# A change to a kernel

A Trainium2 kernel in raw Bass. Each change is traced through the code before it is run; then its result is given, and at the end why.

## The inputs

From the reference program:

~~~python
kernel_name = 'mk_seq_postln_d1_jaxref_r8_1211c7'
~~~

The reference program's inputs, by name, type and shape:

~~~text
L0_attn_hidden_states: float32 [2, 1024, 256]
L0_attn_Wqkv: float32 [8192, 256]
L0_attn_Wz: float32 [4096, 256]
L0_attn_Wb: float32 [32, 256]
L0_attn_Wa: float32 [32, 256]
L0_attn_conv_w: float32 [8192, 4]
L0_attn_dt_bias: float32 [32]
L0_attn_A_log: float32 [32]
L0_attn_norm_w: float32 [128]
L0_attn_Wout: float32 [256, 4096]
L0_ffn_weight: float32 [256, 256]
L0_ffn_scale_weight: float32 [256]
L0_ffn_bias: float32 [256]
~~~

## The kernel

This version passes the check below.

~~~python
from contextlib import ExitStack
import numpy as np
import concourse.bass as bass
from concourse import mybir
from concourse.alu_op_type import AluOpType as ALU
F32 = mybir.dt.float32
ACT = mybir.ActivationFunctionType
P = 128
HID = 256
KT = HID // P
NB = 2
NV = 2
U = NB * NV
KH = 16
NVH = KH * NV
SEQ = 1024
NC = SEQ // P
ITEMS = KH * NC
AHEAD = 3
TAPS = 4
WIN = P + TAPS - 1
NX = NC + AHEAD
RING = 4
BLK = 16
NBLK = P // BLK
LANES = NBLK * U
TILES = 6
WCOLS = TILES * KT * P
WSLOT = WCOLS + 4 * TAPS
NSC = 5
L2_EPS = 1e-6
RMS_EPS = 1e-6
LN_EPS = 1e-5
C_ID, C_LE, C_GT, C_ONE, C_OFF, C_LOW, C_END = (
    0, P, 2 * P, 3 * P, 4 * P, 5 * P, 5 * P + BLK * BLK)
def build(nc, xwin, xtok, wall, wab, dtb, alog, normw, wout, fw, fscale, fbias, const, out):
    ctx = ExitStack()
    with ctx:
        def sb(name, shape, dt=F32):
            return ctx.enter_context(nc.sbuf_tensor(name, shape, dt))
        def sem(name):
            return ctx.enter_context(nc.semaphore(name))
        xw = sb("xw", [P, NX, KT, NB, WIN])
        wh = sb("wh", [P, WSLOT])
        wo = sb("wo", [P, KH + 1, NV, HID])
        cst = sb("cst", [P, C_END])
        sc = sb("sc", [P, ITEMS + AHEAD, NSC, U])
        acc = sb("acc", [P, NC, NB, HID])
        nw = sb("nw", [P, 1])
        state = sb("state", [P, NB, NV, P])
        ident, le, gt = cst[:, C_ID:C_ID + P], cst[:, C_LE:C_LE + P], cst[:, C_GT:C_GT + P]
        ones, off = cst[:, C_ONE:C_ONE + P], cst[:, C_OFF:C_OFF + P]
        kq = sb("kq", [P, RING, NB, 2, P])
        zs = sb("zs", [P, RING, U, P])
        vt = sb("vt", [P, RING, U, P])
        kd = sb("kd", [P, RING, U, P])
        mp = sb("mp", [P, RING, U, 2, P])
        si = sb("si", [P, RING, NSC, U])
        tq = sb("tq", [P, RING, 4])
        moff = sb("moff", [P, 2, U, P])
        tu = sb("tu", [P, 2, 2, U, P])
        ufin = sb("ufin", [P, U, P])
        early = mp[:].rearrange("p r u n i -> p (r u n i)")
        tt, ta, tb, la, ea, eb = (early[:, 512 * n:512 * (n + 1)].rearrange("p (m h) -> p m h", h=NVH) for n in range(6))
        gall = early[:, 3072:3584].rearrange("p (m u) -> p m u", u=U)
        nega = early[:, 3584:3584 + NVH]
        rows = sb("rows", [P, 2 * NVH])
        wabs = sb("wabs", [P, KT, 2 * NVH])
        ckq = sb("ckq", [P, NB, 2, P])
        cv = sb("cv", [P, NB, NV, P])
        vch = sb("vch", [P, NB, NV, P])
        gle = sb("gle", [P, U, P])
        dec = sb("dec", [P, U, P])
        junk = sb("junk", [P, 8, P])
        ss = sb("ss", [P, 4])
        rec = sb("rec", [P, 4])
        bp = sb("bp", [P, U])
        wk = sb("wk", [P, U])
        nk = sb("nk", [P, NB])
        half = sb("half", [P, U])
        mhalf = sb("mhalf", [P, U])
        n1, n1t, n2 = (sb(n, [P, U, P]) for n in ("n1", "n1t", "n2"))
        v1, v2 = sb("v1", [P, U, P]), sb("v2", [P, U, P])
        lanes = sb("lanes", [LANES, BLK, BLK])
        tl = sb("tl", [LANES, 2, BLK, BLK])
        step_ = BLK * P + BLK
        m_flat = nc.dram_tensor("m_rows", (U * NBLK * step_,), F32).ap()
        m_rows = m_flat.rearrange("(u x) -> u x", u=U)[:, 0:P * P].rearrange("u (r i) -> r u i", i=P)
        m_diagonal = m_flat.rearrange("(l x) -> l x", x=step_)[:, 0:BLK * P].rearrange(
            "l (a i) -> l a i", a=BLK)[:, :, 0:BLK]
        from_lanes = nc.dram_tensor("from_lanes", (NBLK, 2, U, BLK, BLK), F32).ap()
        prod = sb("prod", [LANES, BLK * BLK])
        dl = sb("dl", [P, U, P])
        ys = sb("ys", [P, U, P])
        os_ = sb("os", [P, U, P])
        og = sb("og", [P, U, P])
        eq = sb("eq", [P, NB])
        sso, var, rstd = sb("sso", [P, U]), sb("var", [P, U]), sb("rstd", [P, U])
        ps = [ctx.enter_context(nc.psum_tensor(f"bank{i}", [P, 512], F32)) for i in range(8)]
        def bank(g, a=None, b=None):
            v = ps[g % 8][:]
            if a is None:
                return v
            return v[:, 0:a * b].rearrange("p (a b) -> p a b", a=a)
        in_x, in_w, in_c, in_wo = sem("in_x"), sem("in_w"), sem("in_c"), sem("in_wo")
        in_acc, lanes_in, lanes_via, blocks_out, blocks_via, outs = (
            sem(n) for n in "in_acc lanes_in lanes_via blocks_out blocks_via outs".split())
        (p_k, p_q, p_v0, p_v1, p_z, p_ks, p_qs, p_n, p_nt, p_n2, p_v1m, p_v2m, p_v3m, p_v4m, p_y, p_py,
         p_up, p_qkt, p_vt, p_d, p_kk, p_ot, p_wo) = (sem("pe_" + n) for n in (
            "k q v0 v1 z ks qs n nt n2 inv1 inv2 inv3 inv4 y py up qkt vt d kk ot wo").split())
        a_tap, a_thz, a_thkq, a_thv, a_n, a_nt, a_n2, a_o1, a_y, a_ss, a_sso, a_dec = (
            sem("act_" + n) for n in "tap thz thkq thv n nt n2 o1 y ss sso dec".split())
        (d_cvk, d_cvq, d_cv0, d_cv1, d_kq, d_v, d_z, d_dl, d_nt, d_v1, d_v2, d_v3, d_u, d_o, d_s, d_tq, d_rec, d_bp,
         d_wk, d_kd, d_vt, d_mp, d_var, d_on, d_og, d_acc, d_eq, d_si) = (sem("dve_" + n) for n in (
            "cvk cvq cv0 cv1 kq v z dl nt v1 v2 v3 u o s tq rec bp wk kd vt mp var on og acc eq si").split())
        d_tap = [sem(f"dve_tap_{n}") for n in ("k", "q", "v0", "v1")]
        g_le, g_off, g_pm, g_blk, g_nk, g_rstd, g_step = (
            sem("pool_" + n) for n in "le off p blk nk rstd step".split())
        pre, pre_a, pre_d, pre_p = sem("pre"), sem("pre_act"), sem("pre_dve"), sem("pre_pe")
        def wait(eng, s, value):
            if isinstance(value, int) and value <= 0:
                return
            eng.wait_ge(s, value)
        def bc(ap, at, n):
            v = ap.unsqueeze(at)
            shape = list(v.shape)
            shape[at] = n
            return v.broadcast_to(shape)
        def by_batch(ap):
            return ap.rearrange("p (b v) -> p b v", b=NB)
        def slots(eng, body):
            for t in range(-AHEAD, 0):
                body(t, t % RING, t + AHEAD, None)
            with eng.Fori(0, KH) as kh:
                with eng.Fori(0, NC // RING) as lap:
                    for r in range(RING):
                        body(kh * NC + lap * RING + r, r, lap * RING + r + AHEAD, (kh, lap))
        over = xw[:].rearrange("p a b c d -> p (a b c d)")
        wfo = sb("wfo", [P, KT, HID])
        wfi = sb("wfi", [P, KT, HID])
        fsc = sb("fsc", [P, KT])
        brow = sb("brow", [P, HID])
        yt = [kq[:, n].rearrange("p b n i -> p (b n) i") for n in range(RING)]
        stats = sb("stats", [P, NC * NB, 6])
        mv = sb("mv", [P, NC * NB, 2])
        lrs = sb("lrs", [P, NC * NB])
        nhalf = sb("nhalf", [P, NC * NB])
        f_in, f_w, f_wt, f_wc, f_b, f_h, f_st, f_mv, f_eps, f_rs, f_y, f_t, f_tc, f_o = (
            sem("last_" + n) for n in "in w wt wc b h st mv eps rs y t tc o".split())
        block = ctx.enter_context(nc.Block())
        @block.sync
        def _(sp):
            sp.dma_start(xw[:], xwin).then_inc(in_x, 16)
            sp.dma_start(cst[:], const).then_inc(in_c, 16)
            sp.dma_start(wabs[:], wab).then_inc(in_c, 16)
            sp.dma_start(rows[:, 0:NVH], dtb.broadcast_to([P, NVH])).then_inc(in_c, 16)
            sp.dma_start(rows[:, NVH:2 * NVH], alog.broadcast_to([P, NVH])).then_inc(in_c, 16)
            sp.dma_start(nw[:], normw).then_inc(in_c, 16)
            sp.dma_start(wh[:], wall[0]).then_inc(in_w, 16)
            sp.dma_start(wo[:], wout).then_inc(in_wo, 16)
            sp.dma_start(wfo[:], fw).then_inc(f_in, 16)
            sp.dma_start(fsc[:], fscale).then_inc(f_in, 16)
            sp.dma_start(brow[:], fbias.broadcast_to([P, HID])).then_inc(f_in, 16)
            sp.dma_start(acc[:, 1:NC], xtok[:, 0:NC - 1]).then_inc(in_acc, 16)
            sp.dma_start(acc[:, 0], xtok[:, NC - 1]).then_inc(in_acc, 16)
            registers = []
            count_step = (4, 16, 1, 16 * NBLK, 16, 32, 1)
            def count_at(t):
                mb = t + 2
                return (4 * (mb + 1), 16 * mb, mb, 16 * NBLK * (mb - 1), 16 * (mb + 1), 32 * mb, t + 1)
            def body(t, r, cx, loop):
                steady = not isinstance(t, int)
                mb, rb, rt = t + 2, (r + 2) % RING, (r + 1) % 2
                if not steady:
                    counts = count_at(t)
                (mt_m, lanes_m, solved_m, placed_m, lanes_via_m, via_m, read_m) = registers if steady else counts
                back = steady or mb > 0
                if steady or mb >= 0:
                    wait(sp, d_mp, mt_m)
                    wait(sp, lanes_in, lanes_m)
                    sp.dma_start(m_rows, mp[:, rb, :, 0, :]).then_inc(lanes_via, 16)
                if back:
                    wait(sp, g_blk, solved_m)
                    wait(sp, blocks_out, placed_m)
                    for h in range(2):
                        sp.dma_start(from_lanes[:, h].rearrange("p u a b -> u p (a b)"),
                                     tl[:, h].rearrange("l a b -> l (a b)")).then_inc(blocks_via, 16)
                if steady or mb >= 0:
                    sp.wait_ge(lanes_via, lanes_via_m)
                    sp.dma_start(lanes[:], m_diagonal).then_inc(lanes_in, 16)
                if back:
                    sp.wait_ge(blocks_via, via_m)
                    wait(sp, d_acc, read_m)
                    for p in range(NBLK):
                        sp.dma_start(tu[BLK * p:BLK * (p + 1), rt, :, :, BLK * p:BLK * (p + 1)],
                                     from_lanes[p].rearrange("h u a b -> a (h u) b")).then_inc(blocks_out, 16)
                if steady:
                    for c, up in zip(registers, count_step):
                        sp.reg_add(c, c, up)
                elif t == -1:
                    for first_ in count_at(0):
                        registers.append(sp.alloc_register(f"count{len(registers)}"))
                        sp.reg_mov(registers[-1], first_)
            slots(sp, body)
            sp.wait_ge(lanes_in, 16 * (ITEMS + AHEAD - 1))
            sp.wait_ge(blocks_out, 16 * NBLK * (ITEMS + AHEAD - 2))
            for c in range(NC):
                sp.wait_ge(f_y, NC + c + 1)
                sp.dma_start(out[c], acc[:, (c + 1) % NC]).then_inc(outs, 16)
            sp.wait_ge(outs, 16 * NC)
        @block.tensor
        def _(pe):
            pe.wait_ge(in_x, 16)
            pe.wait_ge(in_c, 16 * 5)
            for cb in range(NC * NB):
                c, b = divmod(cb, NB)
                for k in range(KT):
                    last = nc.tensor.matmul(
                        ps[cb // 8][:, (cb % 8) * 64:(cb % 8 + 1) * 64], xw[:, c, k, b, TAPS - 1:WIN],
                        wabs[:, k, :], start=k == 0, stop=k == KT - 1)
            last.then_inc(pre_p, 1)
            pe.wait_ge(pre_d, 14)
            for n, tri in enumerate((le, gt, ones)):
                last = nc.tensor.matmul(ps[2 + n][:], tri, gall.rearrange("p a b -> p (a b)"), start=True, stop=True)
            last.then_inc(pre_p, 1)
            def body(t, r, cx, loop):
                steady = not isinstance(t, int)
                m1, m2, m3 = t + AHEAD, t + 1, t
                r1, r3 = (r + AHEAD) % RING, r
                e2 = (r + 1) % 2
                do2, do3 = steady or t + 1 >= 0, steady
                w = wh[:, 0:WCOLS].rearrange("p (n k c) -> p n k c", n=TILES, k=KT)
                def units(g, done, left, right):
                    for u in range(U):
                        last = nc.tensor.matmul(bank(g, U, P)[:, u], left(u), right(u), start=True, stop=True)
                    last.then_inc(done, 1)
                def project(g, n, done):
                    for k in range(KT):
                        last = nc.tensor.matmul(bank(g, NB, WIN), w[:, n, k, :], xw[:, cx, k, :, :],
                                                start=k == 0, stop=k == KT - 1)
                    last.then_inc(done, 1)
                def times_state(g, n, done):
                    for b in range(NB):
                        last = nc.tensor.matmul(bank(g, NB, 2 * P)[:, b], kq[:, r3, b, n, :],
                                                state[:, b].rearrange("p v d -> p (v d)"), start=True, stop=True)
                    last.then_inc(done, 1)
                if not steady:
                    wait(pe, a_dec, m1)
                if do3:
                    pe.wait_ge(a_nt, m3 + 1)
                    units(0, p_v1m, lambda u: n1[:, u], lambda u: tu[:, r3 % 2, 1, u])
                if steady and r == 1:
                    pe.wait_ge(in_w, loop[0] * 16 + loop[1] * 16 + 16)
                elif not steady and t == -AHEAD:
                    pe.wait_ge(in_w, 16)
                    pe.wait_ge(pre_a, 7)
                    pe.wait_ge(pre, 1)
                wait(pe, d_vt, m1)
                project(2, 0, p_k)
                wait(pe, d_mp, 4 * m1)
                project(4, 1, p_q)
                if do3:
                    pe.wait_ge(d_kd, m1)
                    pe.wait_ge(a_n2, m3 + 1)
                    pe.wait_ge(d_v1, m3 + 1)
                    units(1, p_v2m, lambda u: n2[:, u], lambda u: v1[:, u])
                    pe.wait_ge(d_on, m3 + 1)
                    times_state(5, 0, p_ks)
                    to_channels(m3)
                    pe.wait_ge(a_dec, m1)
                    pe.wait_ge(d_v2, m3 + 1)
                    units(3, p_v3m, lambda u: n2[:, u], lambda u: v2[:, u])
                    times_state(7, 1, p_qs)
                wait(pe, d_v2, m3 + 1)
                project(9, 2, p_v0)
                if do3:
                    pe.wait_ge(d_acc, m3 + 1)
                    pe.wait_ge(d_v3, m3 + 1)
                    units(6, p_v4m, lambda u: n2[:, u], lambda u: v2[:, u])
                pe.wait_ge(d_cvk, m1 + 1)
                project(10, 3, p_v1)
                pe.wait_ge(d_cvq, m1 + 1)
                zb = bank(12, U, P).rearrange("p (b v) i -> p v b i", b=NB)
                for v in range(NV):
                    for k in range(KT):
                        last = nc.tensor.matmul(zb[:, v], w[:, 4 + v, k, :], xw[:, cx, k, :, TAPS - 1:WIN],
                                                start=k == 0, stop=k == KT - 1)
                last.then_inc(p_z, 1)
                if do3:
                    pe.wait_ge(d_dl, 4 * (m3 + 1))
                    pe.wait_ge(d_u, m3 + 1)
                    units(11, p_y, lambda u: ufin[:, u], lambda u: dl[:, u])
                if do2:
                    pe.wait_ge(blocks_out, 16 * NBLK * (m2 + 1))
                    pe.wait_ge(g_off, m2 + 1)
                    units(13, p_n, lambda u: moff[:, e2, u], lambda u: tu[:, e2, 0, u])
                if do3:
                    pe.wait_ge(a_y, m3 + 1)
                    pe.wait_ge(g_pm, m3 + 1)
                    units(14, p_py, lambda u: mp[:, r3, u, 1, :], lambda u: ys[:, u])
                    pe.wait_ge(a_o1, 4 * (m3 + 1))
                    units(15, p_up, lambda u: kd[:, r3, u], lambda u: ys[:, u])
                if do2:
                    wait(pe, d_og, m3 + 1)
                    pe.wait_ge(a_n, m2 + 1)
                    for u in range(U):
                        last = nc.tensor.transpose(bank(16, U, P)[:, u], n1[:, u], ident)
                    last.then_inc(p_nt, 1)
                pe.wait_ge(d_cv0, m1 + 1)
                pe.wait_ge(d_kq, m1 + 1)
                for n in range(2 * NB):
                    last = nc.tensor.transpose(bank(17, 4, P)[:, n], kq[:, r1, n % NB, n // NB, :], ident)
                last.then_inc(p_qkt, 1)
                pe.wait_ge(d_v, m1 + 1)
                for u in range(U):
                    last = nc.tensor.transpose(bank(18, U, P)[:, u], vch[:, u // NV, u % NV, :], ident)
                last.then_inc(p_vt, 1)
                pe.wait_ge(g_le, m1 + 1)
                nc.tensor.matmul(bank(19), gt, gle[:].rearrange("p u i -> p (u i)"), start=True, stop=True).then_inc(p_d, 1)
                pe.wait_ge(d_z, m1 + 1)
                for b in range(NB):
                    last = nc.tensor.matmul(bank(20, NB, 2 * P)[:, b], kq[:, r1, b, 0, :],
                                            kq[:, r1, b].rearrange("p n i -> p (n i)"), start=True, stop=True)
                last.then_inc(p_kk, 1)
                if do2:
                    pe.wait_ge(a_n, m2 + 1)
                    pe.wait_ge(a_nt, m2 + 1)
                    units(21, p_n2, lambda u: n1t[:, u], lambda u: n1[:, u])
                if do3:
                    pe.wait_ge(d_o, m3 + 1)
                    out_project(m3, loop[0] + (1 if r else loop[1]))
            def to_channels(m):
                pe.wait_ge(d_on, m + 1)
                for u in range(U):
                    last = nc.tensor.transpose(bank(8, U, P)[:, u], os_[:, u], ident)
                last.then_inc(p_ot, 1)
            def out_project(m, head):
                pe.wait_ge(d_og, m + 1)
                for b in range(NB):
                    for v in range(NV):
                        last = nc.tensor.matmul(bank(22, NB, HID)[:, b], og[:, NV * b + v], wo[:, head, v, :],
                                                start=v == 0, stop=v == NV - 1)
                last.then_inc(p_wo, 1)
            pe.wait_ge(in_wo, 16)
            slots(pe, body)
            to_channels(ITEMS)
            pe.wait_ge(d_o, ITEMS)
            out_project(ITEMS, KH)
            pe.wait_ge(f_w, KT)
            pe.wait_ge(d_mp, 4 * (ITEMS + AHEAD))
            for k in range(KT):
                for o in range(KT):
                    last = nc.tensor.transpose(bank(4, 4, P)[:, KT * k + o], wfo[:, o, k * P:(k + 1) * P], ident)
            last.then_inc(f_wt, 1)
            def rows_to_channels(c):
                pe.wait_ge(f_y, c + 1)
                wait(pe, f_tc, c - 1)
                for b in range(NB):
                    for k in range(KT):
                        last = nc.tensor.transpose(bank(c % 2, 4, P)[:, KT * b + k],
                                                   acc[:, (c + 1) % NC, b, k * P:(k + 1) * P], ident)
                last.then_inc(f_t, 1)
            rows_to_channels(0)
            for c in range(NC):
                if c < NC - 1:
                    rows_to_channels(c + 1)
                pe.wait_ge(f_tc, c + 1)
                pe.wait_ge(f_wc, 1)
                wait(pe, f_h, c - 1)
                for b in range(NB):
                    for k in range(KT):
                        last = nc.tensor.matmul(bank(2 + c % 2, NB, HID)[:, b], yt[c % 2][:, KT * b + k], wfi[:, k],
                                                start=k == 0, stop=k == KT - 1)
                last.then_inc(f_o, 1)
        @block.scalar
        def _(act):
            act.wait_ge(pre_d, 3)
            nc.scalar.activation(ea, ta, ACT.Exp, scale=-1.0).then_inc(pre_a, 1)
            act.wait_ge(pre_a, 1)
            nc.scalar.activation(la, ea, ACT.Ln, bias=1.0).then_inc(pre_a, 1)
            nc.scalar.activation(eb, tb, ACT.Exp, scale=-1.0).then_inc(pre_a, 1)
            nc.scalar.activation(nega, rows[:, NVH:2 * NVH], ACT.Exp).then_inc(pre_a, 1)
            act.wait_ge(pre_p, 2)
            for n in range(3):
                nc.scalar.activation(sc[:, 0:ITEMS, 2 + n, :], ps[2 + n][:].rearrange("p (m u) -> p m u", u=U),
                                     ACT.Exp).then_inc(pre_a, 1)
            def body(t, r, cx, loop):
                steady = not isinstance(t, int)
                m1, m2, m3 = t + AHEAD, t + 1, t
                r1, r3 = (r + AHEAD) % RING, r
                do2, do3 = steady or t + 1 >= 0, steady
                taps = wh[:, WCOLS:WSLOT]
                def tap0(n, dst, g, s, before):
                    act.wait_ge(s, m1 + 1)
                    wait(act, before, m1)
                    nc.scalar.activation(dst, bank(g, NB, WIN)[:, :, 0:P], ACT.Copy,
                                         scale=taps[:, TAPS * n:TAPS * n + 1]).then_inc(a_tap, 1)
                def copy(dst, g, s, done, m, scale=1.0):
                    act.wait_ge(s, m + 1)
                    nc.scalar.activation(dst[:], bank(g, U, P), ACT.Copy, scale=scale).then_inc(done, 1)
                tap0(0, ckq[:, :, 0, :], 2, p_k, d_kq)
                tap0(1, ckq[:, :, 1, :], 4, p_q, d_kq)
                tap0(2, cv[:, :, 0, :], 9, p_v0, d_v)
                if do3:
                    act.wait_ge(p_ot, m3 + 1)
                    for u in range(U):
                        nc.scalar.activation(os_[:, u], bank(7, U, P)[:, u], ACT.Copy,
                                             scale=si[:, r3, 2, u:u + 1]).then_inc(a_o1, 1)
                tap0(3, cv[:, :, 1, :], 10, p_v1, d_v)
                act.wait_ge(d_cvk, m1 + 1)
                act.wait_ge(d_cvq, m1 + 1)
                nc.scalar.activation(kq[:, r1], ckq[:], ACT.Tanh, scale=0.5).then_inc(a_thkq, 1)
                if do3:
                    act.wait_ge(d_og, m3 + 1)
                act.wait_ge(p_z, m1 + 1)
                nc.scalar.activation(zs[:, r1], bank(12, U, P), ACT.Tanh, scale=0.5).then_inc(a_thz, 1)
                if do3:
                    copy(ys, 11, p_y, a_y, m3, -1.0)
                act.wait_ge(d_cv0, m1 + 1)
                act.wait_ge(d_cv1, m1 + 1)
                nc.scalar.activation(vch[:], cv[:], ACT.Tanh, scale=0.5).then_inc(a_thv, 1)
                if steady and r == 0:
                    with act.If(loop[1] > 0):
                        act.dma_start(wh[:], wall[loop[0] + 1]).then_inc(in_w, 16)
                if do2:
                    copy(n1, 13, p_n, a_n, m2)
                if do3:
                    act.wait_ge(d_o, m3 + 1)
                    for u in range(U):
                        nc.scalar.activation(junk[:, 4 + u], os_[:, u], ACT.Square,
                                             accum_out=sso[:, u:u + 1]).then_inc(a_sso, 1)
                if do2:
                    copy(n1t, 16, p_nt, a_nt, m2)
                act.wait_ge(p_qkt, m1 + 1)
                wait(act, d_tq, m1)
                for n in range(2 * NB):
                    nc.scalar.activation(junk[:, n], bank(17, 4, P)[:, n], ACT.Square,
                                         accum_out=ss[:, n:n + 1]).then_inc(a_ss, 1)
                act.wait_ge(p_d, m1 + 1)
                wait(act, d_mp, 4 * m1)
                nc.scalar.activation(dec[:], bank(19, U, P), ACT.Exp).then_inc(a_dec, 1)
                if do2:
                    copy(n2, 21, p_n2, a_n2, m2)
            slots(act, body)
            act.wait_ge(f_wt, 1)
            nc.scalar.activation(wfi[:].rearrange("p k o -> p (k o)"), bank(4), ACT.Copy).then_inc(f_wc, 1)
            for c in range(NC):
                act.wait_ge(f_t, c + 1)
                wait(act, f_o, c - 1)
                nc.scalar.activation(yt[c % 2], bank(c % 2, 4, P), ACT.Copy).then_inc(f_tc, 1)
        @block.vector
        def _(dve):
            nc.vector.memset(state[:], 0.0)
            nc.vector.memset(zs[:, RING - 1], 0.0).then_inc(d_acc, 1)
            nc.vector.memset(os_[:], 0.0).then_inc(d_on, 1)
            nc.vector.memset(tu[:], 0.0)
            nc.vector.memset(half[:], 0.5)
            nc.vector.memset(mhalf[:], -0.5)
            nc.vector.memset(sc[:, ITEMS:], 0.0).then_inc(pre, 1)
            dve.wait_ge(in_c, 16 * 5)
            dve.wait_ge(pre_p, 1)
            n_pre = [0]
            def step(ins):
                n_pre[0] += 1
                ins.then_inc(pre_d, 1)
            for h in range(2):
                ab = ps[h][:].rearrange("p (m n) -> p m n", m=8)
                nc.vector.tensor_tensor(tt[:, 8 * h:8 * h + 8], ab[:, :, NVH:2 * NVH], bc(rows[:, 0:NVH], 1, 8), ALU.add)
                last = nc.vector.tensor_copy(tb[:, 8 * h:8 * h + 8], ab[:, :, 0:NVH])
            step(last)
            dve.wait_ge(pre_d, 1)
            step(nc.vector.tensor_scalar(ta, tt, -1.0, None, ALU.mult))
            dve.wait_ge(pre_d, 2)
            step(nc.vector.tensor_tensor(ta, ta, tt, ALU.max))
            dve.wait_ge(pre_a, 4)
            step(nc.vector.tensor_scalar(eb, eb, 1.0, None, ALU.add))
            dve.wait_ge(pre_d, 4)
            step(nc.vector.reciprocal(eb, eb[:]))
            step(nc.vector.tensor_scalar(tt, tt, 0.0, None, ALU.max))
            dve.wait_ge(pre_d, 6)
            step(nc.vector.tensor_tensor(tt, tt, la, ALU.add))
            dve.wait_ge(pre_d, 7)
            dve.wait_ge(pre_a, 4)
            step(nc.vector.scalar_tensor_tensor(tt, tt, -1.0, bc(nega, 1, NC * NB), ALU.mult, ALU.mult))
            dve.wait_ge(pre_d, 8)
            for b in range(NB):
                src_g = tt.rearrange("p (c b) (k v) -> p b k c v", b=NB, v=NV)[:, b]
                src_b = eb.rearrange("p (c b) (k v) -> p b k c v", b=NB, v=NV)[:, b]
                by_item = lambda ap: ap.rearrange("p (k c) v -> p k c v", k=KH)
                step(nc.vector.tensor_copy(by_item(gall[:, :, NV * b:NV * b + NV]), src_g))
                step(nc.vector.tensor_copy(by_item(sc[:, 0:ITEMS, 0, NV * b:NV * b + NV]), src_g))
                step(nc.vector.tensor_copy(by_item(sc[:, 0:ITEMS, 1, NV * b:NV * b + NV]), src_b))
            dve.wait_ge(pre_a, 7)
            first = sc[:, 0:ITEMS].rearrange("p (k c) n u -> p c k n u", c=NC)[:, 0]
            for n in (2, 4):
                step(nc.vector.memset(first[:, :, n, :], 0.0))
            def body(t, r, cx, loop):
                steady = not isinstance(t, int)
                m1, m2, m3 = t + AHEAD, t + 1, t
                r1, r3 = (r + AHEAD) % RING, r
                e2 = (r + 1) % 2
                do2, do3 = steady or t + 1 >= 0, steady
                taps = wh[:, WCOLS:WSLOT]
                tiles = ((ckq[:, :, 0, :], 2, d_cvk), (ckq[:, :, 1, :], 4, d_cvq),
                         (cv[:, :, 0, :], 9, d_cv0), (cv[:, :, 1, :], 10, d_cv1))
                def conv(*steps):
                    for n, i in steps:
                        dst, g, done = tiles[n]
                        if i == 1:
                            dve.wait_ge(a_tap, 4 * m1 + n + 1)
                        else:
                            dve.wait_ge(d_tap[n], 2 * m1 + i - 1)
                        nc.vector.scalar_tensor_tensor(
                            dst, bank(g, NB, WIN)[:, :, i:i + P], taps[:, TAPS * n + i:TAPS * n + i + 1], dst,
                            ALU.mult, ALU.add).then_inc(d_tap[n] if i < TAPS - 1 else done, 1)
                def silu2(dst, x, tanh_done, done):
                    dve.wait_ge(tanh_done, m1 + 1)
                    nc.vector.scalar_tensor_tensor(dst, dst, 1.0, x, ALU.add, ALU.mult).then_inc(done, 1)
                flat = lambda ap: ap.rearrange("p a b i -> p (a b i)")
                if not steady and t == -AHEAD:
                    dve.wait_ge(pre, 1)
                    dve.wait_ge(pre_d, 16)
                nc.vector.tensor_scalar(si[:, r1], sc[:, m1], 1.0, None, ALU.mult).then_inc(d_si, 1)
                if do3:
                    dve.wait_ge(p_v1m, m3 + 1)
                    nc.vector.tensor_tensor(v1[:], tu[:, r3 % 2, 1], bank(0, U, P), ALU.subtract).then_inc(d_v1, 1)
                conv((0, 1), (0, 2))
                if do3:
                    dve.wait_ge(p_v2m, m3 + 1)
                    dve.wait_ge(d_v1, m3 + 1)
                    nc.vector.tensor_tensor(v2[:], v1[:], bank(1, U, P), ALU.add).then_inc(d_v2, 1)
                conv((0, 3), (1, 1), (1, 2), (1, 3))
                if do3:
                    dve.wait_ge(p_v3m, m3 + 1)
                    nc.vector.tensor_tensor(v2[:], v1[:], bank(3, U, P), ALU.add).then_inc(d_v3, 1)
                    dve.wait_ge(p_ks, m3 + 1)
                    for u in range(U):
                        nc.vector.scalar_tensor_tensor(dl[:, u], bank(5, U, P)[:, u], si[:, r3, 2, u:u + 1],
                                                       vt[:, r3, u], ALU.mult, ALU.subtract).then_inc(d_dl, 1)
                    gate(m3, (r + RING - 1) % RING)
                    dve.wait_ge(p_v4m, m3 + 1)
                    nc.vector.tensor_tensor(ufin[:], v1[:], bank(6, U, P), ALU.add).then_inc(d_u, 1)
                conv((2, 1), (2, 2), (3, 1), (2, 3), (3, 2), (3, 3))
                silu2(flat(kq[:, r1]), flat(ckq[:]), a_thkq, d_kq)
                silu2(zs[:, r1], bank(12, U, P), a_thz, d_z)
                wait(dve, p_vt, m1)
                silu2(flat(vch[:]), flat(cv[:]), a_thv, d_v)
                if do3:
                    dve.wait_ge(p_py, m3 + 1)
                    dve.wait_ge(a_o1, 4 * (m3 + 1))
                    nc.vector.tensor_tensor(os_[:], os_[:], bank(14, U, P), ALU.add).then_inc(d_o, 1)
                    dve.wait_ge(p_up, m3 + 1)
                    for u in range(U):
                        s_u = state[:, u // NV, u % NV]
                        nc.vector.scalar_tensor_tensor(s_u, s_u, si[:, r3, 4, u:u + 1], bank(15, U, P)[:, u],
                                                       ALU.mult, ALU.add).then_inc(d_s, 1)
                    nc.vector.tensor_scalar(eq[:], tq[:, r3, NB:2 * NB], 4 * RMS_EPS * 4 * P, None, ALU.mult).then_inc(d_eq, 1)
                    dve.wait_ge(d_eq, m3 + 1)
                    dve.wait_ge(a_sso, 4 * (m3 + 1))
                    nc.vector.scalar_tensor_tensor(by_batch(var[:]), by_batch(sso[:]), 4.0 / P, bc(eq[:], 2, NV),
                                                   ALU.mult, ALU.add).then_inc(d_var, 1)
                dve.wait_ge(a_ss, 4 * (m1 + 1))
                nc.vector.tensor_scalar(tq[:, r1], ss[:], 0.25, L2_EPS, ALU.mult, ALU.add).then_inc(d_tq, 1)
                dve.wait_ge(d_tq, m1 + 1)
                nc.vector.reciprocal(rec[:], tq[:, r1]).then_inc(d_rec, 1)
                dve.wait_ge(d_rec, m1 + 1)
                dve.wait_ge(d_si, m1 + 1)
                nc.vector.scalar_tensor_tensor(by_batch(bp[:]), bc(rec[:, 0:NB], 2, NV), 0.25, by_batch(si[:, r1, 1, :]),
                                               ALU.mult, ALU.mult).then_inc(d_bp, 1)
                dve.wait_ge(d_bp, m1 + 1)
                nc.vector.tensor_tensor(wk[:], bp[:], si[:, r1, 3, :], ALU.mult).then_inc(d_wk, 1)
                dve.wait_ge(d_wk, m1 + 1)
                dve.wait_ge(p_qkt, m1 + 1)
                nc.vector.tensor_tensor(
                    kd[:, r1].rearrange("p (b v) d -> p b v d", b=NB), bc(bank(17, 4, P)[:, 0:NB], 2, NV),
                    bc(by_batch(wk[:]), 3, P), ALU.mult).then_inc(d_kd, 1)
                dve.wait_ge(p_kk, m1 + 1)
                dve.wait_ge(a_dec, m1 + 1)
                for u in range(U):
                    nc.vector.scalar_tensor_tensor(
                        mp[:, r1, u], bank(20, 4, P)[:, 2 * (u // NV):2 * (u // NV) + 2], bp[:, u:u + 1],
                        bc(dec[:, u], 1, 2), ALU.mult, ALU.mult).then_inc(d_mp, 1)
                dve.wait_ge(p_vt, m1 + 1)
                dve.wait_ge(g_nk, m1 + 1)
                nc.vector.tensor_tensor(vt[:, r1].rearrange("p (b v) d -> p b (v d)", b=NB), bank(18, NB, 2 * P),
                                        bc(nk[:], 2, 2 * P), ALU.mult).then_inc(d_vt, 1)
                if do3:
                    dve.wait_ge(g_rstd, m3 + 1)
                    nc.vector.tensor_tensor(os_[:], os_[:], bc(rstd[:], 2, P), ALU.mult).then_inc(d_on, 1)
                    add_output(m3, loop[1] * RING + r)
            def gate(m, ring):
                dve.wait_ge(p_ot, m + 1)
                nc.vector.scalar_tensor_tensor(og[:], bank(8, U, P), nw[:, 0:1], zs[:, ring], ALU.mult, ALU.mult).then_inc(d_og, 1)
            def add_output(m, place):
                dve.wait_ge(p_wo, m + 1)
                a_c = acc[:, place].rearrange("p b h -> p (b h)")
                nc.vector.tensor_tensor(a_c, a_c, bank(22), ALU.add).then_inc(d_acc, 1)
            dve.wait_ge(f_in, 48)
            for k in range(KT):
                nc.vector.tensor_scalar(wfo[:, k], wfo[:, k], fsc[:, k:k + 1], None, ALU.mult).then_inc(f_w, 1)
            nc.vector.memset(nhalf[:], -0.5)
            dve.wait_ge(in_acc, 32)
            slots(dve, body)
            rows_ = lambda c: acc[:, (c + 1) % NC]
            part = NC * NB // 2
            def statistics(after, c):
                for b in range(NB):
                    nc.vector.bn_stats(stats[:, NB * c + b], rows_(c)[:, b]).then_inc(f_st, 1)
            def variances(after, h):
                dve.wait_ge(f_st, part * (2 * after + h + 1))
                for n in range(part * h, part * (h + 1)):
                    nc.vector.bn_aggr(mv[:, n], stats[:, n]).then_inc(f_mv, 1)
                dve.wait_ge(f_mv, part * (2 * after + h + 1))
                nc.vector.tensor_scalar(lrs[:, part * h:part * (h + 1)], mv[:, part * h:part * (h + 1), 1], LN_EPS,
                                        None, ALU.add).then_inc(f_eps, 1)
            def normalise(after, h):
                dve.wait_ge(f_rs, 2 * after + h + 1)
                for c in range(NC // 2 * h, NC // 2 * (h + 1)):
                    for b in range(NB):
                        n = NB * c + b
                        last = nc.vector.tensor_scalar(rows_(c)[:, b], rows_(c)[:, b], mv[:, n, 0:1], lrs[:, n:n + 1],
                                                       ALU.subtract, ALU.mult)
                    last.then_inc(f_y, 1)
            gate(ITEMS, RING - 1)
            dve.wait_ge(d_acc, ITEMS + 1)
            for c in range(NC // 2):
                statistics(0, c)
            variances(0, 0)
            add_output(ITEMS, 0)
            dve.wait_ge(d_acc, ITEMS + 2)
            for c in range(NC // 2, NC):
                statistics(0, c)
            variances(0, 1)
            normalise(0, 0)
            normalise(0, 1)
            for c in range(NC):
                dve.wait_ge(f_o, c + 1)
                dve.wait_ge(f_b, c + 1)
                a_c = rows_(c).rearrange("p b h -> p (b h)")
                nc.vector.tensor_tensor(a_c, a_c, bank(2 + c % 2), ALU.add).then_inc(f_h, 1)
                dve.wait_ge(f_h, c + 1)
                statistics(1, c)
                if c == NC // 2 - 1:
                    variances(1, 0)
                elif c == NC // 2:
                    normalise(1, 0)
            variances(1, 1)
            normalise(1, 1)
        @block.gpsimd
        def _(pool):
            steps = 2 + 2 * (BLK - 2)
            def body(t, r, cx, loop):
                steady = not isinstance(t, int)
                m1, mb, m3 = t + AHEAD, t + 2, t
                r1, rb, r3 = (r + AHEAD) % RING, (r + 2) % RING, r
                eb_ = (r + 2) % 2
                def key_norm():
                    pool.wait_ge(d_tq, m1 + 1)
                    wait(pool, d_vt, m1)
                    nc.gpsimd.tensor_tensor(nk[:], tq[:, r1, 0:NB], half[:, 0:NB], ALU.pow).then_inc(g_nk, 1)
                def output_norm():
                    if steady:
                        pool.wait_ge(d_var, m3 + 1)
                        nc.gpsimd.tensor_tensor(rstd[:], var[:], mhalf[:], ALU.pow).then_inc(g_rstd, 1)
                pool.wait_ge(d_si, m1 + 1)
                wait(pool, p_d, m1)
                nc.gpsimd.tensor_tensor(gle[:], bc(si[:, r1, 0, :], 2, P), bc(le, 1, U), ALU.mult).then_inc(g_le, 1)
                if steady or mb >= 0:
                    wait(pool, d_mp, 4 * (mb + 1))
                    wait(pool, p_nt, mb - 1)
                    nc.gpsimd.tensor_tensor(moff[:, eb_], mp[:, rb, :, 0, :], bc(off, 1, U), ALU.mult).then_inc(g_off, 1)
                    nc.gpsimd.tensor_tensor(mp[:, rb, :, 1, :], mp[:, rb, :, 1, :], bc(le, 1, U), ALU.mult).then_inc(g_pm, 1)
                    pool.wait_ge(lanes_in, 16 * (mb + 1))
                    wait(pool, blocks_via, 32 * mb)
                    done = 0
                    def own():
                        pool.wait_ge(g_step, steps * mb + done)
                    low = cst[0:LANES, C_LOW:C_END].rearrange("p (a b) -> p a b", a=BLK)
                    all1 = bc(cst[0:LANES, C_ONE:C_ONE + BLK], 1, BLK)
                    one = cst[0:LANES, C_ONE:C_ONE + BLK]
                    nc.gpsimd.tensor_tensor(tl[:, 0], lanes[:].rearrange("p a b -> p b a"), low, ALU.mult).then_inc(g_step, 1)
                    done += 1
                    own()
                    diagonal = tl[:, 0].rearrange("p a b -> p (a b)")[:, 0::BLK + 1]
                    nc.gpsimd.tensor_tensor(diagonal, one, one, ALU.mult).then_inc(g_step, 1)
                    done += 1
                    for j in range(1, BLK - 1):
                        n = BLK - 1 - j
                        part = prod[:, 0:n * j].rearrange("p (i c) -> p i c", i=n)
                        own()
                        nc.gpsimd.tensor_tensor(part, bc(lanes[:, j, j + 1:], 2, j), bc(tl[:, 0, j, 0:j], 1, n),
                                                ALU.mult).then_inc(g_step, 1)
                        done += 1
                        own()
                        nc.gpsimd.tensor_tensor(tl[:, 0, j + 1:, 0:j], tl[:, 0, j + 1:, 0:j], part,
                                                ALU.subtract).then_inc(g_step, 1)
                        done += 1
                    key_norm()
                    own()
                    nc.gpsimd.tensor_tensor(tl[:, 1], tl[:, 0].rearrange("p a b -> p b a"), all1, ALU.mult).then_inc(g_blk, 1)
                else:
                    key_norm()
                output_norm()
            slots(pool, body)
            part = NC * NB // 2
            def inverse_root(after, h):
                pool.wait_ge(f_eps, 2 * after + h + 1)
                v = lrs[:, part * h:part * (h + 1)]
                nc.gpsimd.tensor_tensor(v, v, nhalf[:, 0:part], ALU.pow).then_inc(f_rs, 1)
            inverse_root(0, 0)
            inverse_root(0, 1)
            for c in range(NC):
                pool.wait_ge(f_t, c + 1)
                nc.gpsimd.tensor_tensor(acc[:, (c + 1) % NC], acc[:, (c + 1) % NC], bc(brow[:], 1, NB),
                                        ALU.add).then_inc(f_b, 1)
                if c == NC // 2:
                    inverse_root(1, 0)
            inverse_root(1, 1)
    return nc
def constants():
    i = np.arange(P)
    c = np.zeros((P, C_END), np.float32)
    c[:, C_ID:C_ID + P] = np.eye(P)
    c[:, C_LE:C_LE + P] = i[:, None] <= i[None, :]
    c[:, C_GT:C_GT + P] = i[:, None] > i[None, :]
    c[:, C_ONE:C_ONE + P] = 1
    c[:, C_OFF:C_OFF + P] = (i[:, None] // BLK) < (i[None, :] // BLK)
    j = np.arange(BLK)
    c[:, C_LOW:C_END] = -(j[:, None] > j[None, :]).astype(np.float32).reshape(1, -1)
    return c
def kernel(L0_attn_hidden_states, L0_attn_Wqkv, L0_attn_Wz, L0_attn_Wb, L0_attn_Wa, L0_attn_conv_w, L0_attn_dt_bias,
           L0_attn_A_log, L0_attn_norm_w, L0_attn_Wout, L0_ffn_weight, L0_ffn_scale_weight, L0_ffn_bias):
    import concourse.bacc as bacc
    from concourse.bass_utils import run_bass_kernel_spmd
    x = np.asarray(L0_attn_hidden_states)
    xt = np.zeros((NB, HID, SEQ + TAPS - 1), x.dtype)
    xt[:, :, TAPS - 1:] = x.transpose(0, 2, 1)
    win = np.stack([xt[:, :, (c % NC) * P:(c % NC) * P + WIN] for c in range(NX)])
    win = win.reshape(NX, NB, KT, P, WIN).transpose(3, 0, 2, 1, 4)
    wqkv, cw = np.asarray(L0_attn_Wqkv), np.asarray(L0_attn_conv_w)
    kd_ = KH * P
    def heads(a):
        q, k, v = a[:kd_], a[kd_:2 * kd_], a[2 * kd_:]
        v = v.reshape(KH, NV, P, -1)
        return [k.reshape(KH, P, -1), q.reshape(KH, P, -1), v[:, 0], v[:, 1]]
    z = np.asarray(L0_attn_Wz).reshape(KH, NV, P, HID)
    tiles = np.stack(heads(wqkv) + [z[:, 0], z[:, 1]], 1)
    wt = tiles.reshape(KH, TILES, P, KT, P).transpose(0, 4, 1, 3, 2).reshape(KH, P, WCOLS)
    taps = np.stack(heads(cw), 1).transpose(0, 2, 1, 3).reshape(KH, P, 4 * TAPS)
    wall = np.concatenate([wt, taps], 2)
    wall = np.concatenate([wall, wall[:1]], 0)
    wab = np.concatenate([np.asarray(L0_attn_Wb), np.asarray(L0_attn_Wa)], 0)
    wab = wab.reshape(2 * NVH, KT, P).transpose(2, 1, 0)
    wout = np.asarray(L0_attn_Wout).reshape(HID, KH, NV, P).transpose(3, 1, 2, 0)
    wout = np.concatenate([wout[:, :1], wout], 1)
    arrays = dict(
        xwin=win, xtok=x.reshape(NB, NC, P, HID).transpose(2, 1, 0, 3), wall=wall, wab=wab,
        dtb=np.asarray(L0_attn_dt_bias)[None], alog=np.asarray(L0_attn_A_log)[None],
        normw=np.asarray(L0_attn_norm_w)[:, None], wout=wout,
        fw=np.asarray(L0_ffn_weight).reshape(KT, P, HID).transpose(1, 0, 2),
        fscale=np.asarray(L0_ffn_scale_weight).reshape(KT, P).T, fbias=np.asarray(L0_ffn_bias)[None],
        const=constants())
    arrays = {n: np.ascontiguousarray(a) for n, a in arrays.items()}
    nc = bacc.Bacc("TRN2", target_bir_lowering=False, num_devices=1)
    args = {n: nc.dram_tensor(n, a.shape, mybir.dt.from_np(a.dtype), kind="ExternalInput").ap() for n, a in arrays.items()}
    out = nc.dram_tensor("out", (NB, SEQ, HID), F32, kind="ExternalOutput").ap()
    build(nc, out=out.rearrange("b (c p) h -> c p b h", c=NC), **args)
    r = run_bass_kernel_spmd(nc, [arrays], core_ids=[0])
    return r.results[0]["out"]
~~~

## The check

Each version is built for the chip and then run in the instruction-level simulator with its race detector on. The run must end, and the outputs must be finite and agree with the reference within bounds. A version can fail by a data race, a semaphore race, a deadlock, NaN or inf, wrong values, a read of memory that it has not written, or a refusal by the build. The simulator fills memory that was never written with NaN and refuses most reads of bytes that still belong to an earlier tile. The race detector takes semaphore waits and drains, with what follows from them, as order. Queue order serves between TensorE's matmuls and transposes, except in the row-tile case below; on another engine it does not order a compute instruction's write after an earlier compute instruction's read, whatever the distance. It also counts as data races, when nothing orders them, two engines on one PSUM bank and 32-partition quadrant, reads included; two matmuls from different row tiles of one tiling mode into one bank and quadrant; and two Pool instructions in which different Q7 cores both read or both write the same 16 partitions, the cores being counted from each operand's start partition. A wait on an engine's compute instruction covers its earlier compute instructions. Most reads of SBUF or PSUM bytes last written under another tensor's name are refused, padding included.

## Change 1, to the kernel above

~~~diff
--- before.py
+++ after.py
@@ -260,25 +260,26 @@
                 wait(pe, d_mp, 4 * m1)
                 project(4, 1, p_q)
                 if do3:
+                    pe.wait_ge(d_on, m3 + 1)
+                    pe.wait_ge(a_n2, m3 + 1)
+                    times_state(5, 0, p_ks)
                     pe.wait_ge(d_kd, m1)
                     pe.wait_ge(a_n2, m3 + 1)
                     pe.wait_ge(d_v1, m3 + 1)
                     units(1, p_v2m, lambda u: n2[:, u], lambda u: v1[:, u])
-                    pe.wait_ge(d_on, m3 + 1)
-                    times_state(5, 0, p_ks)
                     to_channels(m3)
+                    times_state(7, 1, p_qs)
                     pe.wait_ge(a_dec, m1)
                     pe.wait_ge(d_v2, m3 + 1)
                     units(3, p_v3m, lambda u: n2[:, u], lambda u: v2[:, u])
-                    times_state(7, 1, p_qs)
                 wait(pe, d_v2, m3 + 1)
                 project(9, 2, p_v0)
+                pe.wait_ge(d_cvk, m1 + 1)
+                project(10, 3, p_v1)
                 if do3:
                     pe.wait_ge(d_acc, m3 + 1)
                     pe.wait_ge(d_v3, m3 + 1)
                     units(6, p_v4m, lambda u: n2[:, u], lambda u: v2[:, u])
-                pe.wait_ge(d_cvk, m1 + 1)
-                project(10, 3, p_v1)
                 pe.wait_ge(d_cvq, m1 + 1)
                 zb = bank(12, U, P).rearrange("p (b v) i -> p v b i", b=NB)
                 for v in range(NV):
@@ -400,12 +401,12 @@
                     nc.scalar.activation(dst[:], bank(g, U, P), ACT.Copy, scale=scale).then_inc(done, 1)
                 tap0(0, ckq[:, :, 0, :], 2, p_k, d_kq)
                 tap0(1, ckq[:, :, 1, :], 4, p_q, d_kq)
-                tap0(2, cv[:, :, 0, :], 9, p_v0, d_v)
                 if do3:
                     act.wait_ge(p_ot, m3 + 1)
                     for u in range(U):
                         nc.scalar.activation(os_[:, u], bank(7, U, P)[:, u], ACT.Copy,
                                              scale=si[:, r3, 2, u:u + 1]).then_inc(a_o1, 1)
+                tap0(2, cv[:, :, 0, :], 9, p_v0, d_v)
                 tap0(3, cv[:, :, 1, :], 10, p_v1, d_v)
                 act.wait_ge(d_cvk, m1 + 1)
                 act.wait_ge(d_cvq, m1 + 1)
@@ -429,13 +430,13 @@
                     for u in range(U):
                         nc.scalar.activation(junk[:, 4 + u], os_[:, u], ACT.Square,
                                              accum_out=sso[:, u:u + 1]).then_inc(a_sso, 1)
-                if do2:
-                    copy(n1t, 16, p_nt, a_nt, m2)
                 act.wait_ge(p_qkt, m1 + 1)
                 wait(act, d_tq, m1)
                 for n in range(2 * NB):
                     nc.scalar.activation(junk[:, n], bank(17, 4, P)[:, n], ACT.Square,
                                          accum_out=ss[:, n:n + 1]).then_inc(a_ss, 1)
+                if do2:
+                    copy(n1t, 16, p_nt, a_nt, m2)
                 act.wait_ge(p_d, m1 + 1)
                 wait(act, d_mp, 4 * m1)
                 nc.scalar.activation(dec[:], bank(19, U, P), ACT.Exp).then_inc(a_dec, 1)
@@ -524,23 +525,27 @@
                 if do3:
                     dve.wait_ge(p_v1m, m3 + 1)
                     nc.vector.tensor_tensor(v1[:], tu[:, r3 % 2, 1], bank(0, U, P), ALU.subtract).then_inc(d_v1, 1)
-                conv((0, 1), (0, 2))
+                conv((0, 1), (0, 2), (0, 3), (1, 1))
                 if do3:
                     dve.wait_ge(p_v2m, m3 + 1)
                     dve.wait_ge(d_v1, m3 + 1)
                     nc.vector.tensor_tensor(v2[:], v1[:], bank(1, U, P), ALU.add).then_inc(d_v2, 1)
-                conv((0, 3), (1, 1), (1, 2), (1, 3))
-                if do3:
-                    dve.wait_ge(p_v3m, m3 + 1)
-                    nc.vector.tensor_tensor(v2[:], v1[:], bank(3, U, P), ALU.add).then_inc(d_v3, 1)
                     dve.wait_ge(p_ks, m3 + 1)
                     for u in range(U):
                         nc.vector.scalar_tensor_tensor(dl[:, u], bank(5, U, P)[:, u], si[:, r3, 2, u:u + 1],
                                                        vt[:, r3, u], ALU.mult, ALU.subtract).then_inc(d_dl, 1)
+                conv((1, 2))
+                if do3:
+                    dve.wait_ge(p_v3m, m3 + 1)
+                    nc.vector.tensor_tensor(v2[:], v1[:], bank(3, U, P), ALU.add).then_inc(d_v3, 1)
+                conv((1, 3))
+                if do3:
                     gate(m3, (r + RING - 1) % RING)
+                conv((2, 1))
+                if do3:
                     dve.wait_ge(p_v4m, m3 + 1)
                     nc.vector.tensor_tensor(ufin[:], v1[:], bank(6, U, P), ALU.add).then_inc(d_u, 1)
-                conv((2, 1), (2, 2), (3, 1), (2, 3), (3, 2), (3, 3))
+                conv((2, 2), (3, 1), (2, 3), (3, 2), (3, 3))
                 silu2(flat(kq[:, r1]), flat(ckq[:]), a_thkq, d_kq)
                 silu2(zs[:, r1], bank(12, U, P), a_thz, d_z)
                 wait(dve, p_vt, m1)
@@ -574,16 +579,16 @@
                 nc.vector.tensor_tensor(
                     kd[:, r1].rearrange("p (b v) d -> p b v d", b=NB), bc(bank(17, 4, P)[:, 0:NB], 2, NV),
                     bc(by_batch(wk[:]), 3, P), ALU.mult).then_inc(d_kd, 1)
+                dve.wait_ge(p_vt, m1 + 1)
+                dve.wait_ge(g_nk, m1 + 1)
+                nc.vector.tensor_tensor(vt[:, r1].rearrange("p (b v) d -> p b (v d)", b=NB), bank(18, NB, 2 * P),
+                                        bc(nk[:], 2, 2 * P), ALU.mult).then_inc(d_vt, 1)
                 dve.wait_ge(p_kk, m1 + 1)
                 dve.wait_ge(a_dec, m1 + 1)
                 for u in range(U):
                     nc.vector.scalar_tensor_tensor(
                         mp[:, r1, u], bank(20, 4, P)[:, 2 * (u // NV):2 * (u // NV) + 2], bp[:, u:u + 1],
                         bc(dec[:, u], 1, 2), ALU.mult, ALU.mult).then_inc(d_mp, 1)
-                dve.wait_ge(p_vt, m1 + 1)
-                dve.wait_ge(g_nk, m1 + 1)
-                nc.vector.tensor_tensor(vt[:, r1].rearrange("p (b v) d -> p b (v d)", b=NB), bank(18, NB, 2 * P),
-                                        bc(nk[:], 2, 2 * P), ALU.mult).then_inc(d_vt, 1)
                 if do3:
                     dve.wait_ge(g_rstd, m3 + 1)
                     nc.vector.tensor_tensor(os_[:], os_[:], bc(rstd[:], 2, P), ALU.mult).then_inc(d_on, 1)
@@ -654,14 +659,6 @@
                 m1, mb, m3 = t + AHEAD, t + 2, t
                 r1, rb, r3 = (r + AHEAD) % RING, (r + 2) % RING, r
                 eb_ = (r + 2) % 2
-                def key_norm():
-                    pool.wait_ge(d_tq, m1 + 1)
-                    wait(pool, d_vt, m1)
-                    nc.gpsimd.tensor_tensor(nk[:], tq[:, r1, 0:NB], half[:, 0:NB], ALU.pow).then_inc(g_nk, 1)
-                def output_norm():
-                    if steady:
-                        pool.wait_ge(d_var, m3 + 1)
-                        nc.gpsimd.tensor_tensor(rstd[:], var[:], mhalf[:], ALU.pow).then_inc(g_rstd, 1)
                 pool.wait_ge(d_si, m1 + 1)
                 wait(pool, p_d, m1)
                 nc.gpsimd.tensor_tensor(gle[:], bc(si[:, r1, 0, :], 2, P), bc(le, 1, U), ALU.mult).then_inc(g_le, 1)
@@ -695,12 +692,14 @@
                         nc.gpsimd.tensor_tensor(tl[:, 0, j + 1:, 0:j], tl[:, 0, j + 1:, 0:j], part,
                                                 ALU.subtract).then_inc(g_step, 1)
                         done += 1
-                    key_norm()
                     own()
                     nc.gpsimd.tensor_tensor(tl[:, 1], tl[:, 0].rearrange("p a b -> p b a"), all1, ALU.mult).then_inc(g_blk, 1)
-                else:
-                    key_norm()
-                output_norm()
+                pool.wait_ge(d_tq, m1 + 1)
+                wait(pool, d_vt, m1)
+                nc.gpsimd.tensor_tensor(nk[:], tq[:, r1, 0:NB], half[:, 0:NB], ALU.pow).then_inc(g_nk, 1)
+                if steady:
+                    pool.wait_ge(d_var, m3 + 1)
+                    nc.gpsimd.tensor_tensor(rstd[:], var[:], mhalf[:], ALU.pow).then_inc(g_rstd, 1)
             slots(pool, body)
             part = NC * NB // 2
             def inverse_root(after, h):
~~~

### Trace

1. Hunks in order.
- PE, middle of the slot: `times_state(5, 0, p_ks)` moves before `units(1, p_v2m, ...)`, with waits on `d_on` and `a_n2`. `times_state(7, 1, p_qs)` moves from after `units(3, ...)` to right after `to_channels(m3)`. Banks 5, 1, 0 (8 % 8), 7, 3.
- PE: `project(10, 3, p_v1)` with its `d_cvk` wait moves before `units(6, p_v4m, ...)`. Banks 2 and 6.
- ACT: `tap0(2, ...)` (bank 1, `p_v0`) moves after the four `os_` activations (bank 7, `p_ot`).
- ACT: the `n1t` copy (bank 0) moves after the `ss` squares (bank 1).
- DVE: the conv steps are interleaved anew, `dl` moves before the second `v2`, and `gate` follows conv (1,3).
- DVE: `vt` (bank 18 % 8 = 2, `g_nk`) moves before the `mp` products (bank 4, `d_mp`).
- Pool: `key_norm` and `output_norm` are inlined. `nk` now comes after `g_blk` rather than before the `tl[:, 1]` copy.

2. Bank 5 and the state, with t = m3 = 0 and m1 = 3. Bank 5 was last written by `units(13, ...)` and `units(21, ...)` in slot -1, and ACT read it through the `n1` and `n2` copies. `a_n2` stands at m3+1 = 1 after slot -1, and the added `pe.wait_ge(a_n2, m3 + 1)` covers both copies. The state is updated by DVE before `d_on`. `d_on` starts at 1 and is 2 after slot 0, so `pe.wait_ge(d_on, m3 + 1)` at slot 1 covers the update of slot 0. The early `times_state(5)` is ordered.

3. Is bank 7 free when `times_state(7, 1, p_qs)` writes it earlier? Its last user is `units(15, p_up, ...)` of the previous slot, read by the DVE state update. DVE issues `d_on` after that, and PE waits for `d_on`. The `a_dec` wait that used to precede it concerns bank 19 % 8 = 3, and it still stands before `units(3, ...)`. The write side is ordered against the past.

4. Who orders the reader of bank 7? ACT reads it in `nc.scalar.activation(os_[:, u], bank(7, U, P)[:, u], ACT.Copy, ...)`. The only wait directly before is `act.wait_ge(p_ot, m3 + 1)`. `p_ot` is incremented by the last transpose in `to_channels`. PE order after the change is `units(1)`, `to_channels(m3)`, then `times_state(7, 1, p_qs)`. A wait on `p_ot` covers PE instructions up to the transposes, not the two matmuls into bank 7 behind them.

5. Does another wait cover it? `p_qs` appears in the semaphore list and in the `times_state(7, ...)` call, and no engine waits for it. Before the change ACT ran `tap0(2, ..., 9, p_v0, d_v)` first. Its `act.wait_ge(s, m1 + 1)` on `p_v0` is met only by `project(9, 2, p_v0)`, which PE issued after `times_state(7)`, so it covered the write. That wait now comes after the reads.

6. Remaining ACT waits ahead of the reads in slot 0: `p_k` >= 4 and `p_q` >= 4, both from projections issued before bank 7 is written, and `d_kq` >= 3, from slot -1. Everything earlier in ACT's queue belongs to slot -1 or before. Could `p_ot` at m3+1 be met later than the slot's own transposes? It starts at 0 and rises once per steady slot, so the value 1 comes from slot 0's `to_channels`. Nothing orders the bank 7 matmuls before the ACT reads.

7. Timing in slot 0: once the last transpose completes, PE goes on with two matmuls of 256 columns into bank 7 while ACT is released to read it. The Trainium skill's PSUM page says that a TensorE write and a ScalarE read on one bank and quadrant collide, and that the chip does not arbitrate. Middle trip m3 = 50: `p_ot` >= 51 leaves the same gap, with slot 49's `units(15)` result as the stale content. Last trip m3 = 127 is the same. In slot 0 no earlier write to bank 7 exists, since the prologue runs neither `units(15)` nor `times_state(7)`, so an early read could also meet unwritten words. The underlying fault is the unordered pair.

8. PE `project(10)`: bank 2 was last read by the conv steps on `p_k`, and `d_cvk` >= m1+1 covers them. Conv (0,3) now precedes the `v2` add on DVE and needs only `a_tap` and `d_tap[0]`. `units(6)` keeps `d_acc` and `d_v3`. Both hold.

9. Is there a cycle through DVE's conv (2,1) before `ufin`? It needs `a_tap` >= 4*m1+3, so ACT must pass `p_ot` and `p_v0`. PE reaches `project(9)` after `d_v2`, which DVE issued earlier. `project(10)` needs `d_cvk`, also issued, and `units(6)` needs `d_v3`, issued before conv (1,3). No cycle.

10. The `n1t` copy: bank 0 is next written by `units(0, ...)` after `a_nt`, and PE's `units(21)` waits for `a_nt`. The squares need `p_qkt`, which PE issues before the 21 group. No cycle, and `n1t` is protected by `p_nt` following the previous slot's 21 group in PE order.

11. `vt` before `mp`: DVE waits for `g_nk` >= m1+1 before it writes `mp` of m1. Pool in that slot needs `d_mp` >= 4*(t+3) = 4*m1, already given by the previous slot, then `lanes_in` >= 16*(mb+1). SP's side of that needs `d_mp` at 4*m1, `g_blk` of the earlier slot and `d_acc` of the slot before. Nothing there needs `mp` of m1. PE's `project(2)` waits for `d_vt`, which covers bank 2, and bank 4 has its own `d_mp` wait. This closes. Pool's `own()` before `tl[:, 1]` is kept.

12. Ranking: slots, cycles and counts of the other moves hold. The one fault is met in slot 0 and again in each steady slot: ACT's read of bank 7 behind `p_ot` alone, against the matmuls counted by the never-awaited `p_qs`. No wait orders them on any schedule, so the forecast is a data race. A read of unwritten PSUM in slot 0 is the less likely first report.

Verdict before the run: it fails with a data race (chance of passing: 3 in 100).

### Result

The version read memory that it had not written, or went out of bounds.

~~~text
RuntimeError: Attempt to read data for psum tensor bank7 (id: 8) accessed memory that's uninitialized
~~~

## Trying a fix

Steps 4 to 6 found this: ACT's `os_` copies read `bank7` behind `p_ot` alone. The message's uninitialized `bank7` is the slot 0 form in step 7. ACT must wait for `p_qs`, which keeps `times_state(7, 1, p_qs)` and `tap0(2, ...)` where the change put them.

~~~diff
--- before.py
+++ after.py
@@ -404,4 +404,5 @@
                 if do3:
                     act.wait_ge(p_ot, m3 + 1)
+                    act.wait_ge(p_qs, m3 + 1)
                     for u in range(U):
                         nc.scalar.activation(os_[:, u], bank(7, U, P)[:, u], ACT.Copy,
~~~

`p_qs` rises once per steady slot, so m3 + 1 names this slot's two matmuls into bank 7. PE reaches them without anything ACT issues after the copies, so no cycle appears. The next increment follows `d_on`, which follows `a_o1`, so the new wait races with no later count. The remaining risk is a second fault among the moved convolutions, `vt` or `nk`, hidden by the first; recounting their banks and waits shows none. Chance of passing: 91 in 100.

The patched version passed the check.

The run confirms that the wait on `p_qs` is enough for this check; the patched version was not run on a chip. The patch cures the fault and undoes no line of the change. It gives up only the unsafe overlap of ACT's copies with the two bank 7 matmuls. Since `p_qs` follows the transposes in PE's queue, it could also have replaced `p_ot`, which no run tested. The moved hunks passed together and are not proven one by one.

## Why change 1 failed

The check refuses a read of memory that the version has not written, and a wait on an engine's compute instruction covers that engine's earlier compute instructions, not its later ones. Before the change, ACT's wait on `p_v0` in `tap0(2, ...)` protected the reads, since `project(9, 2, p_v0)` followed the bank 7 matmuls. A chip would be harmed: by the Trainium skill's PSUM page, colliding reads mostly return wrong data. A read that comes before the matmuls takes whatever the bank held.

The trace in hindsight. Steps 4 to 6 reach the cause. Step 12 goes wrong in the ranking: "A read of unwritten PSUM in slot 0 is the less likely first report." It took the data race as the forecast without comparing the moments at which the two can be reported.

Step 7 already held what was needed: no earlier write to bank 7 exists. ACT is released when the last transpose completes, while the bank 7 matmuls stand behind that transpose in the PE queue. The very first read can therefore meet a bank with no content, and that stops the run at the read itself. Slot 0 should have been weighed apart from later slots, where `units(15, ...)` leaves written but stale words and the race is what remains.

The deciding closings in steps 2, 3 and 8 to 11 hold, and the patched version passed.

To carry over. When a reordering removes the wait that covered a read, check whether the first trip's producer is also the first writer ever of the bytes read; if so, the missing order can surface as a read of unwritten memory rather than as a data race.
